# A change to a kernel

A Trainium2 kernel in raw Bass. Each change is traced through the code before it is run; then its result is given, and at the end why.

## The inputs

From the reference program:

~~~python
kernel_name = 'mk_seq_preln_d1_jaxref_r8_d210f3'
~~~

The reference program's inputs, by name, type and shape:

~~~text
L0_attn_hidden_states: float32 [8, 256, 256]
L0_attn_freqs_cis: float32 [256, 32]
L0_attn_Wq: float32 [256, 3072]
L0_attn_Wkv_a: float32 [256, 128]
L0_attn_kv_gamma: float32 [64]
L0_attn_kv_beta: float32 [64]
L0_attn_Wkv_b: float32 [64, 4096]
L0_attn_Wout: float32 [2048, 256]
L0_ffn_gate_w: float32 [256, 8]
L0_ffn_w_gate: float32 [8, 256, 176]
L0_ffn_w_up: float32 [8, 256, 176]
L0_ffn_w_down: float32 [8, 176, 256]
L0_ffn_sw_gate: float32 [256, 352]
L0_ffn_sw_up: float32 [256, 352]
L0_ffn_sw_down: float32 [352, 256]
~~~

## The kernel

This version passes the check below. Parts that the changes do not touch are left out, as marked.

~~~python
from contextlib import ExitStack
import concourse.bass as bass
from concourse import mybir
F32 = mybir.dt.float32
F32R = mybir.dt.float32r
I32 = mybir.dt.int32
ALU = mybir.AluOpType
ACT = mybir.ActivationFunctionType
AX = mybir.AxisListType
P = 128
B, S, D = 8, 256, 256
NT = S // P
# ... lines 13 to 20 left out
HS = 2 * H
ES = -(-HS // P)
# ... lines 23 to 25 left out
TOP = 2
# ... lines 27 to 32 left out
TILES = TOP * B * S // P + E - 1
# ... lines 34 to 36 left out
FIRST = 4
# ... lines 38 to 43 left out
class Events:
    def __init__(self, nc, ctx):
# ... lines 46 to 68 left out
        self.gu_full, self.silu_done, self.unit_done, self.uhi_done, self.ulo_done, self.down_done, self.acc_done = map(
            sem, ("gu_full", "silu_done", "unit_done", "uhi_done", "ulo_done", "down_done", "acc_done"))
# ... lines 71 to 76 left out
        self.gathered = [sem(f"gathered{b}") for b in range(B)]
# ... lines 78 to 84 left out
class Layer:
    def __init__(self, nc, ctx):
# ... lines 87 to 102 left out
        shapes = {"mgu": [P, KD, E, 2, H], "sgu": [P, 2 * KD, HS], "sd": [P, ES, D]}
# ... lines 104 to 109 left out
        self.before = sb("before", [P, P], F32R)
# ... lines 111 to 130 left out
        self.x2 = sb("x2", [P, B, NT, D])
        self.slots = sb("slots", [P, B, TOP, NT], I32)
        self.weight = sb("weight", [P, B, NT, E])
# ... lines 134 to 157 left out
def products(nc):
    def three(out, pairs, start=True, stop=True, skip=False):
        last = None
        terms = [t for sh, sl, mh, ml in pairs for t in ((sh, mh), (sh, ml), (sl, mh))]
        for n, (stat, mov) in enumerate(terms):
# ... lines 163 to 167 left out
    ev, three = L.events, products(nc)
# ... lines 169 to 192 left out
def prepare_act(nc, L, act):
    ev = L.events
    copy = lambda out, src: nc.scalar.activation(out, src, ACT.Copy)
    def prep_normal(b):
# ... lines 197 to 199 left out
        for j in range(NT):
            last = nc.scalar.activation(L.xhat_a[:, j, :], L.x2[:, b, j, :], ACT.Identity, scale=L.rstd_a[:, j:j + 1], bias=L.off_a[:, j:j + 1])
# ... lines 202 to 213 left out
def chains(nc, L, dve):
    vec, bn = nc.vector, L.bn
    def minus_hi(lo, src, hi):
        return vec.tensor_tensor(lo, src, hi.bitcast(F32), ALU.subtract)
    def step(ins, carry=False):
        L.steps += 1
        ins.then_inc(L.events.dve_step, 1)
        dve.wait_ge(L.events.dve_step, L.steps)
        if carry:
            vec.memset(L.carrier[:, :], 0.0)
    def moments(src, mean, var, done):
        for j in range(NT):
            last = vec.bn_stats(bn[:, j, :], src(j))
        step(last, carry=True)
# ... lines 228 to 230 left out
        vec.tensor_scalar(mean[:, :, 0], mean[:, :, 0], -1.0, None, ALU.mult)
        vec.tensor_scalar(var[:, :], mean[:, :, 1], EPS, None, ALU.add).then_inc(done, 1)
    return step, moments, minus_hi
def prepare_dve(nc, L, dve):
    ev, vec = L.events, nc.vector
    step, moments, minus_hi = chains(nc, L, dve)
    kp, krot = L.kp, L.krot
    def prep_moments(b):
# ... lines 239 to 241 left out
        moments(lambda j: L.x2[:, b, j, :], L.mean_a, L.var_a, ev.vara_done)
# ... lines 243 to 250 left out
    def prep_rot(b):
# ... lines 252 to 256 left out
        for n, (x, trig) in enumerate(((evens, L.kcos), (odds, L.ksin), (evens, L.ksin), (odds, L.kcos))):
            last = vec.tensor_tensor(krot[:, n, :, :], x, trig[:, :, :], ALU.mult)
        last.then_inc(ev.kr_done, 1)
    def prep_kn(b):
# ... lines 261 to 264 left out
        for j in range(NT):
            last = vec.tensor_scalar(kp[:, j, 0:RANK], L.kv_spot(b)[:, j * P:j * P + RANK], L.rstd_k[:, j:j + 1], L.off_k[:, j:j + 1],
                                     ALU.mult, ALU.add)
# ... lines 268 to 272 left out
def rounding(nc, L):
    gp, one = nc.gpsimd, L.one
    def hi_of(hi, src):
# ... lines 276 to 278 left out
        return gp.tensor_tensor(hi, src, ones.to_broadcast(list(src.shape)), ALU.mult)
    return hi_of
def prepare_pool(nc, L, pool):
    ev, gp, hi_of = L.events, nc.gpsimd, rounding(nc, L)
    kp, krot = L.kp, L.krot
    def power(var, mean, rstd, off, ready, free, part, done, b):
# ... lines 285 to 289 left out
        gp.tensor_tensor(off[:, :], mean[:, :, 0], rstd[:, :], ALU.mult).then_inc(done, 1)
# ... lines 291 to 294 left out
    def prep_kp(b):
# ... lines 296 to 299 left out
        gp.tensor_tensor(kp[:, :, RANK + HR:P], krot[:, 2, :, :], krot[:, 3, :, :], ALU.add)
# ... lines 301 to 303 left out
        gp.tensor_tensor(lat, lat, wide(L.gamma), ALU.mult).then_inc(ev.kp_part, 1)
        pool.wait_ge(ev.kp_part, b + 1)
        gp.tensor_tensor(lat, lat, wide(L.beta), ALU.add).then_inc(ev.kp_done, 1)
# ... lines 307 to 315 left out
def expert_parts(L, d):
# ... lines 317 to 328 left out
    loads, splits = shared_down(P, 0, ES - 1)
    short = shared_down(HS - (ES - 1) * P, ES - 1, ES)
    parts = [shared(d["sw_gate"], 0), shared(d["sw_up"], 1), (loads + short[0], splits + short[1])]
    for e in (0, HALF):
        parts += [expert(src, g, k, e) for g, src in enumerate((d["w_gate"], d["w_up"])) for k in range(KD)]
# ... lines 334 to 355 left out
def weights(nc, L, d):
    with ExitStack() as ctx:
# ... lines 358 to 385 left out
        with nc.Block() as block:
            @block.sync
            def _(sp):
# ... lines 389 to 391 left out
                def load_x(b):
                    sp.dma_start(L.x2[:, b, :, :], d["x"][b, :, :].rearrange("(j p) m -> p j m", p=P)).then_inc(ev.in_loaded[b], 16)
# ... lines 394 to 409 left out
                for n, (loads, _) in enumerate(L.parts[0:PARTS]):
# ... lines 411 to 449 left out
            def _(pe):
# ... lines 451 to 455 left out
                for n, trig in enumerate((cos4, sin4)):
# ... lines 457 to 494 left out
            def _(dve):
# ... lines 496 to 501 left out
                def step(ins):
                    nonlocal steps
                    steps += 1
                    ins.then_inc(angle_step, 1)
                    dve.wait_ge(angle_step, steps)
# ... lines 507 to 510 left out
                step(nc.vector.tensor_scalar(tu, th, 1.0 / two_pi, to_round, ALU.mult, ALU.add))
                step(nc.vector.tensor_scalar(tu, tu, -to_round, None, ALU.add))
                step(nc.vector.scalar_tensor_tensor(an, tu, -first, th, ALU.mult, ALU.add))
                step(nc.vector.scalar_tensor_tensor(an, tu, -second, an, ALU.mult, ALU.add))
                step(nc.vector.scalar_tensor_tensor(an, tu, -(two_pi - first - second), an, ALU.mult, ALU.add))
                nc.vector.tensor_scalar(an, an, 3.1415925, -3.1415925, ALU.min, ALU.max).then_inc(angle_done, 1)
                dve.wait_ge(angle_done, 1)
                step(nc.vector.scalar_tensor_tensor(tu, an, -1.0, an, ALU.mult, ALU.min))
                nc.vector.tensor_scalar(tu, tu, two_pi / 4, None, ALU.add).then_inc(cos_angle, 1)
                dve.wait_ge(trig_turned, 1)
                even, odd = slice(RANK, RANK + HR), slice(RANK + HR, RANK + DR)
                nc.vector.tensor_scalar(L.qcos[RANK:P, :], L.ps_q[RANK:P, 0, :], SCALE, None, ALU.mult)
                nc.vector.tensor_scalar(L.qsin[even, :], L.ps_m[even, 0, :], -SCALE, None, ALU.mult)
                nc.vector.tensor_scalar(L.qsin[odd, :], L.ps_m[odd, 0, :], SCALE, None, ALU.mult)
# ... lines 525 to 577 left out
            def _(pool):
# ... lines 579 to 588 left out
                for count, stride, base, down in ((E, ROOM, 0, 0), (ROOM // P, P, 0, 0), (TILES, 1, 0, 0), (1, 1, 0, 1), (TILES, P, TOP * TOKENS, 1),
# ... lines 590 to 598 left out
                for g, loaded in enumerate(heads_in):
# ... lines 600 to 611 left out
def loop(nc, L, d):
    ev = L.events
    with ExitStack() as ctx:
# ... lines 615 to 617 left out
        ys = nc.dram_tensor("routed_out", (TOP * TOKENS + TILES * P, D), F32, kind="Internal").ap()
# ... lines 619 to 636 left out
        choice = sb("choice", [P, TOP, NT, E])
        where = sb("where", [P, NT, E])
        row_f = sb("row_f", [P, TOP, NT])
# ... lines 640 to 670 left out
        room = TOP * NT * D
        got = [t[:, :, :, :, :].rearrange("p k e g h -> p (k e g h)").bitcast(F32)[:, n * room:(n + 1) * room].rearrange("p (k j m) -> p k j m", k=TOP, j=NT)
# ... lines 673 to 680 left out
        def gu_spot(n):
            return (L.ps_q, L.ps_s[1])[(n - (n >= ES * FIRST) * ES * FIRST) % 2]
# ... lines 683 to 695 left out
        def _(sp):
# ... lines 697 to 700 left out
            def load_turned(b):
# ... lines 702 to 705 left out
                else:
                    sp.wait_ge(ev.gu_full, ES * (b - 5))
# ... lines 708 to 718 left out
            def store_out(b):
                sp.wait_ge(ev.fin_done, b + 1)
                sp.dma_start(d["out"][b, :, :].rearrange(by_token, p=P), L.x2[:, b, :, :]).then_inc(ev.out_stored, 16)
# ... lines 722 to 725 left out
            def gather(b):
                sp.dma_start(got[b][:, :, :, :].rearrange("p k j m -> p (k j) m"),
                             ys[b * TOP * S:(b + 1) * TOP * S, :].rearrange("(n p) m -> p n m", p=P)).then_inc(ev.gathered[b], 16)
            clear()
            for g in range(PAIRS + NP):
# ... lines 731 to 739 left out
                if g == PAIRS:
                    for b in range(2, FIRST):
# ... lines 742 to 744 left out
            for j in range(TILES):
                load_rows(j)
                if j >= 4 and FIRST <= j < B:
# ... lines 748 to 756 left out
        def _(pe):
# ... lines 758 to 836 left out
            def rank(b):
                pe.wait_ge(ev.masks_done, b + 1)
                for n, (terms, at) in enumerate((([(L.before, 0)], 0), ([(L.ones, 0), (L.before, 1)], 1), ([(L.ones, 0), (L.ones, 1)], 2))):
                    for m, (stat, j) in enumerate(terms):
                        last = nc.tensor.matmul(misc[:, 0, at * E:(at + 1) * E], stat[:, :], both[:, j, :], start=m == 0, stop=m == len(terms) - 1)
                last.then_inc(ev.rank_full, 1)
            def gate_up(b, m):
                n = ES * b + m
# ... lines 845 to 851 left out
                elif n == ES * FIRST:
# ... lines 853 to 862 left out
            def down(b, m):
                n = ES * b + m
# ... lines 865 to 867 left out
                if m == 0 and b >= 1:
                    pe.wait_ge(ev.acc_done, b)
                rows = chunk_rows(m)
                for j in range(NT):
                    last = three(ps_d[:, j, :], [(u_hi[n % 3][0:rows, tile(j)], u_lo[n % 3][0:rows, tile(j)],
                                                       L.sd_hi[0:rows, m, :], L.sd_lo[0:rows, m, :])],
                                 start=m == 0 and j == 0, stop=m == ES - 1, skip=True)
# ... lines 875 to 990 left out
            last = ES * B - 1
            for n in range(ES * FIRST, ES * B + 2):
                if n <= last:
                    if n == ES * FIRST + 1:
                        pe.wait_ge(ev.y_done, TILES)
                    gate_up(*divmod(n, ES))
                if n >= ES * FIRST + 2:
                    down(*divmod(n - 2, ES))
        @block.scalar
        def _(act):
# ... lines 1001 to 1037 left out
            def normal_f(b):
# ... lines 1039 to 1044 left out
                for j in range(NT):
                    last = nc.scalar.activation(xhat_of[b][:, j, 0:D], L.x2[:, b, j, :], ACT.Identity, scale=rstd_f[:, j:j + 1], bias=off_f[:, j:j + 1])
# ... lines 1047 to 1059 left out
            def silu(b, m):
                n = ES * b + m
# ... lines 1062 to 1066 left out
            def unit_hi(b, m):
                n = ES * b + m
# ... lines 1069 to 1164 left out
            for b in range(FIRST, B):
                for m in range(ES):
# ... lines 1167 to 1169 left out
        def _(dve):
# ... lines 1171 to 1174 left out
            def query_cos(g):
# ... lines 1176 to 1178 left out
                vec.tensor_tensor(qf[g % 2][:, :, :], L.ps_q[:, :, :], L.qcos[:, :].unsqueeze(1).to_broadcast([P, 2, S]),
                                  ALU.mult).then_inc(ev.qcos_done, 1)
# ... lines 1181 to 1199 left out
            def attended(g):
# ... lines 1201 to 1204 left out
                vec.tensor_tensor(on[g % 2][:, :], L.ps_o[:, 0, :], norm[:, :], ALU.mult).then_inc(ev.on_done, 1)
            def residual(b):
                dve.wait_ge(ev.out_done, NP * (b + 1))
                vec.tensor_tensor(L.x2[:, b, :, :], L.ps_y[:, :, :], L.x2[:, b, :, :], ALU.add).then_inc(ev.x2_done, 1)
            def moments_f(b):
# ... lines 1210 to 1212 left out
                moments(lambda j: L.x2[:, b, j, :], mean_f, var_f, ev.varf_done)
# ... lines 1214 to 1220 left out
            def masks(b):
                dve.wait_ge(ev.gate_exp_done, b + 1)
                step(vec.reciprocal(einv[:, :], esum[:, :]))
                step(vec.tensor_tensor(score[:, :, 0:E], eprob[:, :, :], einv[:, :].unsqueeze(2).to_broadcast([P, NT, E]), ALU.mult), carry=True)
                for j in range(NT):
                    last = vec.max(L.weight[:, b, j, :], score[:, j, 0:E])
                step(last)
                vec.tensor_copy(first[:, :, 0:1], L.weight[:, b, :, 0:1])
                step(vec.tensor_tensor(L.weight[:, b, :, TOP:E], L.weight[:, b, :, TOP:E],
                                       L.sentinel[:, 0:E - TOP].unsqueeze(1).to_broadcast([P, NT, E - TOP]), ALU.min), carry=True)
                for j in range(NT):
                    vec.match_replace(rest1[:, j, :], first[:, j, :], score[:, j, :], 2.0)
                    last = vec.match_replace(rest2[:, j, :], L.weight[:, b, j, :], score[:, j, :], 2.0)
# ... lines 1234 to 1237 left out
            def places(b):
                dve.wait_ge(ev.rank_full, b + 1)
                got_rank = misc[:, 0, 0:3 * E].rearrange("p (n e) -> p n e", n=3)
                step(vec.tensor_tensor(where[:, :, :], got_rank[:, 0:NT, :], L.base[:, :].unsqueeze(1).to_broadcast([P, NT, E]), ALU.add))
                vec.tensor_tensor(L.base[:, :], got_rank[:, NT, :], L.base[:, :], ALU.add)
                dve.wait_ge(ev.masks_done, b + 1)
                for k in range(TOP):
                    last = vec.tensor_tensor(choice[:, k, :, :], choice[:, k, :, :], where[:, :, :], ALU.mult)
                step(last)
                step(vec.tensor_reduce(row_f[:, :, :], choice[:, :, :, :], AX.X, ALU.add))
                vec.tensor_copy(L.slots[:, b, :, :], row_f[:, :, :]).then_inc(ev.slots_done, 1)
                vec.tensor_copy(xhat_of[b][:, :, D + 1], row_f[:, 0, :]).then_inc(ev.tags_done, 1)
            def tokens(b):
                if b == B - 1:
                    dve.wait_ge(ev.cleared, 16)
                elif b >= 1:
                    dve.wait_ge(ev.scattered, 64 * b)
                vec.tensor_scalar(xhat_of[b][:, :, D], L.token[:, :], float(b * TOP * S), None, ALU.add).then_inc(ev.tags_done, 1)
            def table():
                def by_expert(values):
                    return values.unsqueeze(1).to_broadcast([P, TILES, E])
                step(vec.tensor_tensor(counts[:, :], L.base[:, :], L.first_row[:, :], ALU.subtract))
                vec.tensor_tensor(jump[:, 0:E - 1], counts[:, 1:E], counts[:, 0:E - 1], ALU.subtract)
                vec.tensor_scalar(jump[:, E - 1:E], counts[:, E - 1:E], -1.0, None, ALU.mult)
                step(vec.tensor_tensor(over[:, :, :], counts[:, :].unsqueeze(2).to_broadcast([P, E, ROOM // P]),
                                       L.steps16[:, :].unsqueeze(1).to_broadcast([P, E, ROOM // P]), ALU.is_gt))
                step(vec.tensor_reduce(n_tiles[:, :], over[:, :, :], AX.X, ALU.add))
                step(vec.tensor_tensor_scan(last_tile[:, :], L.ones[:, 0:E].bitcast(F32), n_tiles[:, :], 0.0, ALU.mult, ALU.add))
                step(vec.tensor_tensor(passed[:, :, :], by_expert(last_tile[:, :]),
                                       L.tile_no[:, :].unsqueeze(2).to_broadcast([P, TILES, E]), ALU.is_le))
                step(vec.tensor_tensor(part[:, :, :], passed[:, :, :], by_expert(n_tiles[:, :]), ALU.mult))
                vec.tensor_reduce(begun[:, :], part[:, :, :], AX.X, ALU.add)
                step(vec.tensor_reduce(expert_f[:, :], passed[:, :, :], AX.X, ALU.add))
                vec.tensor_scalar(expert_i[:, :], expert_f[0:1, :], float(E - 1), None, ALU.min).then_inc(ev.table_done, 1)
                vec.tensor_tensor(first_f[:, :], L.tile_no[:, :], begun[:, :], ALU.subtract)
                step(vec.tensor_tensor(passed[:, :, :], passed[:, :, :], by_expert(jump[:, :]), ALU.mult))
                step(vec.tensor_reduce(taken[:, :], passed[:, :, :], AX.X, ALU.add))
                vec.tensor_scalar(first_f[:, :], first_f[:, :], float(P), None, ALU.mult)
                step(vec.tensor_scalar(taken[:, :], taken[:, :], counts[:, 0:1], None, ALU.add))
                step(vec.tensor_scalar(low[:, :], taken[:, :], -float(P), 0.0, ALU.add, ALU.max))
                step(vec.tensor_tensor(low[:, :], low[:, :], first_f[:, :], ALU.min))
                step(vec.scalar_tensor_tensor(row_of[:, :], expert_f[:, :], float(ROOM), low[:, :], ALU.mult, ALU.add))
                vec.tensor_copy(row0_i[:, :], row_of[0:1, :]).then_inc(ev.table_done, 1)
            def leave_out():
                step(vec.tensor_scalar(row_of[:, :], row_of[:, :], L.row_no[:, 0:1], None, ALU.add))
                vec.tensor_tensor(high[:, :], taken[:, :], low[:, :], ALU.subtract)
                step(vec.tensor_tensor(low[:, :], first_f[:, :], low[:, :], ALU.subtract))
                vec.scalar_tensor_tensor(left_out[:, :], high[:, :], L.row_no[:, 0:1], L.spare_row[:, :], ALU.is_le, ALU.mult)
                step(vec.scalar_tensor_tensor(low[:, :], low[:, :], L.row_no[:, 0:1], L.spare_row[:, :], ALU.is_gt, ALU.mult))
                step(vec.tensor_tensor(left_out[:, :], left_out[:, :], low[:, :], ALU.max))
            def rows_to(j):
                dve.wait_ge(ev.xg_loaded[j % 4], 16 * (j // 4 + 1))
                x = xg[j % 4]
                step(vec.scalar_tensor_tensor(is_second[j % 2][:, :], x[:, D + 1:D + 2], row_of[:, j:j + 1], L.second[:, :], ALU.not_equal, ALU.mult))
                vec.scalar_tensor_tensor(to[:, j:j + 1], is_second[j % 2][:, :], x[:, D:D + 1], left_out[:, j:j + 1], ALU.add, ALU.max
                                         ).then_inc(ev.to_done, 1)
            def units(b, m):
                n = ES * b + m
                rows = chunk_rows(m)
                dve.wait_ge(ev.silu_done, n + 1)
                if n >= 2:
                    dve.wait_ge(ev.ulo_done, n - 1)
                vec.tensor_tensor(unit[n % 2][0:rows, :], gu_spot(n)[0:rows, 1, :], gate[n % 2][0:rows, :], ALU.mult).then_inc(ev.unit_done, 1)
            def unit_lo(b, m):
                n = ES * b + m
                rows = chunk_rows(m)
                dve.wait_ge(ev.uhi_done, n + 1)
                if n >= 3:
                    dve.wait_ge(ev.down_done, n - 2)
                minus_hi(u_lo[n % 3][0:rows, :], unit[n % 2][0:rows, :], u_hi[n % 3][0:rows, :]).then_inc(ev.ulo_done, 1)
            def accumulate(b):
                dve.wait_ge(ev.down_done, ES * (b + 1))
                done = ev.acc_done if b < B - 1 else ev.fin_done
                vec.tensor_tensor(L.x2[:, b, :, :], ps_d[:, :, :], L.x2[:, b, :, :], ALU.add).then_inc(done, 1)
            def rows_lo(j):
                dve.wait_ge(ev.xthi_done, j + 1)
                minus_hi(xt_lo[j % 3][:, :, :].rearrange("p k n -> p (k n)"), ps_x[j % 2][:, 0, :],
                         xt_hi[j % 3][:, :, :].rearrange("p k n -> p (k n)")).then_inc(ev.xtlo_done, 1)
            def rows_units(j):
                dve.wait_ge(ev.act_done, j + 1)
                if j >= 2:
                    dve.wait_ge(ev.ut_full, j - 1)
                vec.tensor_tensor(u_g[j % 2][:, :], flat2(ps_g[j % 2])[:, H:2 * H], act_g[j % 2][:, :], ALU.mult).then_inc(ev.u_done, 1)
            def units_lo(j):
                dve.wait_ge(ev.uthi_done, j + 1)
# ... lines 1323 to 1339 stand in the diff
            vec.tensor_copy(first[:, :, 1:E], L.sentinel[:, 0:E - 1].unsqueeze(1).to_broadcast([P, NT, E - 1]))
            for n in range(2):
                last = vec.memset(qswap[n][0:RANK, :, :], 0.0)
            last.then_inc(ev.zeros_set, 1)
            for g in range(3):
                query_cos(g)
            maxima(0)
            maxima(1)
            for g in range(PAIRS):
                i, r = divmod(g, NP)
                if pair(g + 3):
                    query_cos(g + 3)
                if pair(g - 2):
                    attended(g - 2)
                inverse(g)
                if pair(g + 1):
                    maxima(2 * (g + 1))
                spread(g)
                if pair(g - 1):
                    probs_lo(2 * (g - 1))
                    probs_lo(2 * (g - 1) + 1)
                if r == 2 and batch(i - 1):
                    residual(i - 1)
                if r == 3 and batch(i + 1):
                    prep_kv(i + 1)
                if r == 4 and batch(i + 1):
                    prep_rot(i + 1)
                if r == 3 and batch(i - 1):
                    moments_f(i - 1)
                if r == 5 and batch(i + 2):
                    prep_moments(i + 2)
                if r == 0 and batch(i - 2):
                    masks(i - 2)
                if g in part_round:
                    split_lo(part_round[g])
                if r == 2 and batch(i + 1):
                    prep_x(i + 1)
                if r == 5 and batch(i + 1):
                    prep_k(i + 1)
                if routed(i, r) == 6 and batch(i - 1):
                    turned_lo(i - 1)
                if routed(i, r) == 7 and batch(i - 1):
                    gate_max(i - 1)
                if r == 5 and batch(i - 1):
                    tokens(i - 1)
                if r == 4 and batch(i + 1):
                    prep_kn(i + 1)
                if r == 1 and batch(i - 2):
                    places(i - 2)
                if pair(g + 1):
                    maxima(2 * (g + 1) + 1)
            attended(PAIRS - 2)
            probs_lo(HEADS - 2)
            probs_lo(HEADS - 1)
            units(0, 0)
            masks(B - 2)
            attended(PAIRS - 1)
            unit_lo(0, 0)
            units(0, 1)
            places(B - 2)
            residual(B - 1)
            moments_f(B - 1)
            unit_lo(0, 1)
            units(0, 2)
            split_lo(PARTS + 3)
            tokens(B - 1)
            unit_lo(0, 2)
            units(1, 0)
            turned_lo(B - 1)
            unit_lo(1, 0)
            accumulate(0)
            gate_max(B - 1)
            units(1, 1)
            unit_lo(1, 1)
            masks(B - 1)
            units(1, 2)
            unit_lo(1, 2)
            units(2, 0)
            places(B - 1)
            table()
            unit_lo(2, 0)
            units(2, 1)
            accumulate(1)
            unit_lo(2, 1)
            units(2, 2)
            unit_lo(2, 2)
            units(3, 0)
            unit_lo(3, 0)
            accumulate(2)
            units(3, 1)
            unit_lo(3, 1)
            leave_out()
            units(3, 2)
            unit_lo(3, 2)
            accumulate(3)
            rows_lo(0)
            rows_to(0)
            rows_lo(1)
            rows_to(1)
            for j in range(TILES + 2):
                if j < TILES:
                    rows_units(j)
                if 0 <= j - 1 < TILES:
                    units_lo(j - 1)
                if j + 2 < TILES:
                    rows_lo(j + 2)
                    rows_to(j + 2)
# ... lines 1447 to 1457 stand in the diff
            hi_of = rounding(nc, L)
            power, power_a, power_k, prep_kp, prep_latents = prepare_pool(nc, L, pool)
            def power_f(b):
                power(var_f, mean_f, rstd_f, off_f, ev.varf_done, ev.xhf_done, ev.rsf_part, ev.rsf_done, b)
            def rotate(g):
                pool.wait_ge(ev.qraw_done, g + 1)
                qs, to = qswap[g % 2][:, :, :], qf[g % 2][:, :, :]
                gp.tensor_tensor(qs, qs, L.qsin[:, :].unsqueeze(1).to_broadcast([P, 2, S]), ALU.mult).then_inc(ev.qrot_part, 1)
                pool.wait_ge(ev.qrot_part, g + 1)
                pool.wait_ge(ev.qcos_done, g + 1)
                gp.tensor_tensor(to, to, qs, ALU.add).then_inc(ev.qrot_done, 1)
            def query_lo(g):
                pool.wait_ge(ev.qhi_done, g + 1)
                gp.tensor_tensor(q_lo[g % 2][:, :, :], qf[g % 2][:, :, :], q_hi[g % 2][:, :, :].bitcast(F32), ALU.subtract).then_inc(ev.qlo_done, 1)
            def attended_lo(g):
                pool.wait_ge(ev.ohi_done, g + 1)
                gp.tensor_tensor(o_lo[g % 2][:, :], on[g % 2][:, :], o_hi[g % 2][:, :].bitcast(F32), ALU.subtract).then_inc(ev.olo_done, 1)
            def scatter(b):
                pool.wait_ge(ev.slots_done, b + 1)
                pool.wait_ge(ev.tags_done, 2 * (b + 1))
                pool.wait_ge(ev.xhf_done, b + 1)
                if b == 0:
                    pool.wait_ge(ev.cleared, 16)
                for k in range(TOP):
                    for j in range(NT):
                        gp.indirect_dma_start(xs[:, :], bass.IndirectOffsetOnAxis(L.slots[:, b, k, j:j + 1], 0), xhat_of[b][:, j, :], None
                                              ).then_inc(ev.scattered, 16)
            def rows_home(j):
                pool.wait_ge(ev.y_done, j + 1)
                pool.wait_ge(ev.to_done, j + 1)
                gp.indirect_dma_start(ys[:, :], bass.IndirectOffsetOnAxis(to[:, j:j + 1], 0), yb[j % 3][:, :], None).then_inc(ev.y_stored[j % 3], 16)
            pool.wait_ge(ev.zeros_set, 3)
            rotate(0)
            rotate(1)
            query_lo(0)
            rotate(2)
            query_lo(1)
            for g in range(PAIRS):
                i, r = divmod(g, NP)
                if r == 4 and batch(i + 1):
                    power_k(i + 1)
                if r == 4 and batch(i - 1):
                    power_f(i - 1)
                if r == 5 and batch(i + 1):
                    prep_kp(i + 1)
                if r == 7 and batch(i + 1):
                    prep_latents(i + 1)
                if r == 7 and batch(i + 2):
                    power_a(i + 2)
                if pair(g - 3):
                    attended_lo(g - 3)
                if r == 2 and batch(i - 2):
                    scatter(i - 2)
                if pair(g + 3):
                    rotate(g + 3)
                if pair(g + 2):
                    query_lo(g + 2)
            attended_lo(PAIRS - 3)
            attended_lo(PAIRS - 2)
            attended_lo(PAIRS - 1)
            power_f(B - 1)
            scatter(B - 2)
            scatter(B - 1)
            for j in range(TILES):
                rows_home(j)
def layer(nc, d):
    with ExitStack() as ctx:
        L = Layer(nc, ctx)
        L.parts = expert_parts(L, d)
        weights(nc, L, d)
        loop(nc, L, d)
_INS = {"L0_attn_hidden_states": "x", "L0_attn_freqs_cis": "freqs", "L0_attn_Wq": "Wq", "L0_attn_Wkv_a": "Wkv_a",
        "L0_attn_kv_gamma": "gamma", "L0_attn_kv_beta": "beta", "L0_attn_Wkv_b": "Wkv_b", "L0_attn_Wout": "Wout",
        "L0_ffn_gate_w": "gate_w", "L0_ffn_w_gate": "w_gate", "L0_ffn_w_up": "w_up", "L0_ffn_w_down": "w_down",
        "L0_ffn_sw_gate": "sw_gate", "L0_ffn_sw_up": "sw_up", "L0_ffn_sw_down": "sw_down"}
def kernel(**inputs):
    import numpy as np
    import concourse.bacc as bacc
    from concourse.bass_utils import run_bass_kernel_spmd
    nc = bacc.Bacc("TRN2", target_bir_lowering=False, num_devices=1)
# ... lines 1538 to 1546 left out
~~~

## The check

Each version is built for the chip and then run in the instruction-level simulator with its race detector on. The run must end, and the outputs must be finite and agree with the reference within bounds. A version can fail by a data race, a semaphore race, a deadlock, NaN or inf, wrong values, a read of memory that it has not written, or a refusal by the build. The simulator fills memory that was never written with NaN and refuses most reads of bytes that still belong to an earlier tile.

## Change 1, to the kernel above

~~~diff
--- before.py
+++ after.py
@@ -1323,17 +1323,17 @@
                 minus_hi(ut_lo[j % 2][0:HK, :, :].rearrange("p c n -> p (c n)"), ps_u[j % 2][0:HK, 0, :],
                          ut_hi[j % 2][0:HK, :, :].rearrange("p c n -> p (c n)")).then_inc(ev.utlo_done, 1)
             finished = {ES * FIRST + 3 + n: n for n in range(B)}
-            def finish(b):
-                if b < B - 1:
-                    dve.wait_ge(ev.acc_done, b + 1)
-                dve.wait_ge(ev.gathered[b], 16)
-                for k in range(TOP):
-                    for j in range(NT):
-                        last = vec.scalar_tensor_tensor(L.x2[:, b, j, :], got[b][:, k, j, :], L.weight[:, b, j, k:k + 1], L.x2[:, b, j, :],
-                                                        ALU.mult, ALU.add)
-                    if k == 0 or b == B - 1:
-                        step(last)
-                if b < B - 1:
+            def finish(b, k):
+                if k == 0:
+                    if b < B - 1:
+                        dve.wait_ge(ev.acc_done, b + 1)
+                    dve.wait_ge(ev.gathered[b], 16)
+                for j in range(NT):
+                    last = vec.scalar_tensor_tensor(L.x2[:, b, j, :], got[b][:, k, j, :], L.weight[:, b, j, k:k + 1], L.x2[:, b, j, :],
+                                                    ALU.mult, ALU.add)
+                if k == 0 or b == B - 1:
+                    step(last)
+                else:
                     last.then_inc(ev.fin_done, 1)
             vec.memset(flat2(xhat_g), 0.0)
             vec.tensor_copy(score[:, :, E:2 * E], L.sentinel[:, :].unsqueeze(1).to_broadcast([P, NT, E]))
@@ -1447,11 +1447,14 @@
             for n in range(ES * FIRST, ES * B + 1):
                 if n < ES * B:
                     units(*divmod(n, ES))
+                if n in finished:
+                    finish(finished[n], 0)
+                if n < ES * B:
                     unit_lo(*divmod(n, ES))
+                if n in finished:
+                    finish(finished[n], 1)
                 if n % ES == 0 and n > ES * FIRST:
                     accumulate(n // ES - 1)
-                if n in finished:
-                    finish(finished[n])
         @block.gpsimd
         def _(pool):
             gp = nc.gpsimd
~~~

### Trace

1. The diff, hunk by hunk.
   - Hunk 1a: `finish(b)` becomes `finish(b, k)`. The waits on `ev.acc_done` and `ev.gathered[b]` move under `if k == 0`. Each call issues NT = 2 `scalar_tensor_tensor` ops on `L.x2[:, b, j, :]`, reading `got[b]` and `L.weight`.
   - Hunk 1b: `step(last)` is kept for `k == 0 or b == B - 1`. The `last.then_inc(ev.fin_done, 1)` becomes the `else` branch.
   - Hunk 2: in the vector loop over n, `finish(.., 0)` goes between `units` and `unit_lo`. `finish(.., 1)` goes between `unit_lo` and `accumulate`. The old call after `accumulate` is removed.
   - No buffer, PSUM bank, shape or semaphore is added.

2. Constants. The straight-line part calls `units(0, 0)`, `units(0, 1)`, `units(0, 2)` and then `units(1, 0)`, and `down` uses `ES * b + m`, so ES = 3. `FIRST = 4` and `B = 8` are printed. The loop is therefore `range(12, 25)`. `finished = {ES * FIRST + 3 + n: n for n in range(B)}` gives 15:0, 16:1, 17:2, 18:3, 19:4, 20:5, 21:6, 22:7.

3. The branches of hunk 1b. For b < 7 and k = 0 the op takes `step(last)`, as before. For b < 7 and k = 1 it takes `fin_done`, as before. For b = 7 both halves take `step`, and `fin_done` comes from `accumulate(7)` through `done = ev.acc_done if b < B - 1 else ev.fin_done`. Increment counts per semaphore are unchanged: seven from `finish` and one from `accumulate(7)`, eight in all for `store_out`. This closes on `if k == 0 or b == B - 1:`.

4. Is the read-modify-write of `L.x2[:, b, j, :]` still ordered between the halves? `finish(b, 0)` ends in `step(last)`, which waits on `dve_step` for the last op (j = 1). The Vector queue is strict FIFO by the Trainium skill's PSUM page. The j = 0 op precedes the j = 1 op, and the old code had the same wait at the same place between k = 0 and k = 1. The `unit_lo` in between writes `u_lo[n % 3]` and reads `unit` and `u_hi`, none of them x2. The data dependence closes on `step(last)`.

5. Operands. `got[b][:, k, j, :]`, the `[P, 1]` weight and `L.x2` are the same access patterns as before, on the same engine. Only their position changes, so legality does not change.

6. The remaining question is whether each wait in `finish(b, 0)` can still be met from the new position. The wait is `dve.wait_ge(ev.acc_done, b + 1)` for b < 7. The increment is in `accumulate`: `vec.tensor_tensor(L.x2[:, b, :, :], ...).then_inc(done, 1)`, which runs on this same Vector queue. Position in the queue therefore decides.

7. First trips. Before the loop, `accumulate(0)` to `accumulate(3)` have been issued, giving acc_done = 4.
   - n = 12, 13, 14: no `finish`. At n = 12, `n > ES * FIRST` is false, so there is no accumulate.
   - n = 15: units(5,0), then finish(0,0) waits for acc_done >= 1, which holds at 4, and for gathered[0]. Then unit_lo(5,0), finish(0,1) and accumulate(4), making 5.
   - n = 16: finish(1, ·) waits for 2. Met.
   - n = 17: finish(2, ·) waits for 3. Met.

8. Middle trips.
   - n = 18: finish(3,0) waits for 4, and 5 is present. `accumulate(5)` then makes 6.
   - n = 19: finish(4,0) waits for 5. Met.
   - n = 20: finish(5,0) waits for 6. Met by accumulate(5) of n = 18.

9. Trip n = 21. The queue order is now units(7,0), finish(6,0), unit_lo(7,0), finish(6,1), accumulate(6), because `n % ES == 0` and `n // ES - 1 = 6`. `finish(6, 0)` executes `dve.wait_ge(ev.acc_done, 7)`. Increments issued so far come from accumulate(0) to accumulate(5), which is 6. The seventh comes only from `accumulate(6)`, which stands behind this wait on the same queue. In the old text, `accumulate(n // ES - 1)` came before `finish(finished[n])` in the same trip, so the seventh increment was ahead of the wait.

10. Could another engine supply the seventh increment? The printed use of the counter on the tensor queue is a wait: `if m == 0 and b >= 1: pe.wait_ge(ev.acc_done, b)`. This reads acc_done as exactly the number of accumulated batches: for b = 7 it wants 7 before PSUM `ps_d` is restarted. An extra increment elsewhere would let `down(7, 0)` overwrite `ps_d` before accumulate(6) read it, so the count must be one per accumulate. Sync's wait in `load_turned` uses `gu_full`, not this semaphore. No printed line adds another increment.

11. How the block spreads. The Vector sequencer stops before unit_lo(7,0), so `ulo_done` does not reach 22. On the tensor queue, `down(*divmod(21, 3))` = down(7,0) waits for acc_done 7 and never gets it. `fin_done` stays at 6, so `store_out(6)` waits for 7 on sync for ever. No engine can free another.

12. The remaining places, briefly. At n = 22, finish(7, ·) has no acc_done wait, and accumulate(7) comes at n = 24, so that order would hold. Does a wait on `gathered[0]` before `unit_lo(5,0)` make a cycle earlier? `gathered[0]` needs the routed rows stored. PE waits for `y_done` TILES at n = 13, before gate_up(4,1), and units(5,0) at n = 15 depends on a later gate_up, so the routed matmuls are already behind. The placement of the gather calls is left out, so nothing further is claimed there. It cannot remove the block of step 9.

13. Weighing. The data order between the halves closes on `step(last)`, and the `fin_done` count agrees. The fault is that the seventh `acc_done` increment now sits behind its own wait in one in-order queue, at n = 21 with b = 6. It is independent of timing and is met on every schedule. No race or wrong value is seen before it, since trips up to n = 20 keep their ordering. The forecast is a hang.

Verdict before the run: it deadlocks (chance of passing: 2 in 100).

### Result

The version deadlocked.

~~~text
DeadlockException: Deadlock detected!
simulate(): machine quiescent with 5 timeline(s) still parked — deadlock:
  Core 0: DVE waits for an instruction of its own.
  Core 0: DVE is stuck at I-14337 (EventSemaphore, just before kernel.py:1332): acc_done (Sem177) is 6 and must be >= 7. DVE I-14347 (TensorTensor, kernel.py:1311) would add 1, but comes 7 instructions after this wait, on the same engine.
  Core 0: PL is stuck at I-15472 (EventSemaphore, just after kernel.py:1491): barrier_Pool_Activation_PE_DVE_SP_gather (Sem96) is 0 and must be >= 4. SP I-15469 (Drain, just after kernel.py:721) would add 1, but comes 3 instructions after I-1434, where SP is stuck; 3 more instructions would add to it.
  Core 0: PE is stuck at I-9113 (EventSemaphore, just before kernel.py:163): ulo_done (Sem175) is 21 and must be >= 22. DVE I-14343 (TensorTensor, kernel.py:217) would add 1, but comes 4 instructions after I-14337, where DVE is stuck; 2 more instructions would add to it.
  Core 0: ACT is stuck at I-11632 (EventSemaphore, just before kernel.py:1001): unit_done (Sem173) is 22 and must be >= 23. DVE I-14350 (TensorTensor, kernel.py:1300) would add 1, but comes 9 instructions after I-14337, where DVE is stuck; 1 more instruction would add to it.
  Core 0: SP is stuck at I-1434 (DMACopy, kernel.py:721): fin_done (Sem204) is 6 and must be >= 7. DVE I-14345 (TensorScalarPtr, kernel.py:1332) would add 1, but comes 6 instructions after I-14337, where DVE is stuck; 1 more instruction would add to it.
~~~

## Trying a fix

Step 9 found it: DVE parks in `finish(6, 0)` with `acc_done` 6 of 7, seven instructions before `accumulate(6)`. The repair must put that increment ahead; starting `finished` at `ES * FIRST + 4` does so and keeps both halves split around `unit_lo`.

~~~diff
--- before.py
+++ after.py
@@ -1323,5 +1323,5 @@
                 minus_hi(ut_lo[j % 2][0:HK, :, :].rearrange("p c n -> p (c n)"), ps_u[j % 2][0:HK, 0, :],
                          ut_hi[j % 2][0:HK, :, :].rearrange("p c n -> p (c n)")).then_inc(ev.utlo_done, 1)
-            finished = {ES * FIRST + 3 + n: n for n in range(B)}
+            finished = {ES * FIRST + 4 + n: n for n in range(B)}
             def finish(b, k):
                 if k == 0:
~~~

Batches 0 to 7 now finish at n = 16 to 23. Batch 6 comes at n = 22, after `accumulate(6)` at 21; batch 7 comes at 23, stepped before `accumulate(7)` at 24. Both calls stay inside `range(12, 25)`, so `fin_done` still totals eight. The remaining risk is a left-out order on sync, but SP already stood at `store_out(6)` with three instructions to its drain, so the gathers are likely behind it. Chance of passing: 94 in 100.

The patched version passed the check.

The run confirms that the cycle is gone and that the order of the gathers, which the forecast guessed from left-out lines, holds; it was not run on a chip. The patch cures the fault with no added wait, but starts all eight batches one trip later, though batch 6 alone needed it. Moving `accumulate(n // ES - 1)` ahead of `finish(finished[n], 0)` is another place, untested.

## Why change 1 failed

An engine cannot pass a wait that still needs an increment, if that increment stands only later in its own stream. The rule comes from the code and the message. In the kernel before the change, `accumulate(n // ES - 1)` preceded `finish(finished[n])` in each trip that had both, so the increment was always ahead. A chip would hang too (not run), as the Trainium skill gives VectorE a strict FIFO queue.

The trace in hindsight. The forecast of a hang was right, by the right cause. Step 9 decided it.

Step 11 is false in one place: "down(7,0) waits for acc_done 7 and never gets it". PE is stuck on `ulo_done`, 21 against 22, which is the count for n = 21, likely in `down(7, 0)`. The step had itself noted that `ulo_done` would not reach 22; the lines of `down` ahead of its `acc_done` wait are left out.

The result settles step 10: no other instruction supplies the seventh increment. Step 12's doubt about the gathers is settled as far as n = 21 by the failing run, since Vector reached that trip, and to the end of the loop by the patched version, which finishes the batches one trip later.

To carry over. When a call that waits on a counter which only the same engine raises is moved earlier in that engine's loop, recount for every trip the increments that the same engine has issued by then. The trip where the count falls short of the wait decides, here n = 21 with 6 against 7; n = 20, with 6 against 6, still passes.
